# A change to a kernel

A Trainium2 kernel in raw Bass. Each change is traced through the code before it is run; then its result is given, and at the end why.

## The inputs

From the reference program:

~~~python
kernel_name = 'mk_seq_preln_d2_jaxref_r8_0d22b3'
~~~

The reference program's inputs, by name, type and shape:

~~~text
L0_attn_x: float32 [8, 512, 128]
L0_attn_Wq: float32 [128, 128]
L0_attn_Wk: float32 [128, 128]
L0_attn_Wv: float32 [128, 128]
L0_attn_Wbeta: float32 [128, 16]
L0_attn_Wg: float32 [128, 128]
L0_attn_Wout: float32 [128, 128]
L0_attn_ln_g: float32 [128]
L0_attn_ln_b: float32 [128]
L0_ffn_rw1: float32 [128, 512]
L0_ffn_rb1: float32 [512]
L0_ffn_rw2: float32 [512, 8]
L0_ffn_rb2: float32 [8]
L0_ffn_ew1: float32 [8, 128, 512]
L0_ffn_eb1: float32 [8, 512]
L0_ffn_ew2: float32 [8, 512, 128]
L0_ffn_eb2: float32 [8, 128]
L1_attn_ln_w: float32 [128]
L1_attn_ln_b: float32 [128]
L1_attn_Wq: float32 [128, 64]
L1_attn_Wk: float32 [128, 64]
L1_attn_Wv: float32 [128, 128]
L1_attn_gk_w1: float32 [128, 16]
L1_attn_gk_w2: float32 [16, 64]
L1_attn_gk_b2: float32 [64]
L1_attn_Wg: float32 [128, 128]
L1_attn_rms_w: float32 [8]
L1_attn_Wo: float32 [128, 128]
L1_attn_W1: float32 [128, 256]
L1_attn_b1: float32 [256]
L1_attn_W2: float32 [256, 128]
L1_attn_b2: float32 [128]
L1_ffn_router_w: float32 [128, 16]
L1_ffn_router_b: float32 [16]
L1_ffn_w1: float32 [16, 128, 256]
L1_ffn_b1: float32 [16, 256]
L1_ffn_w2: float32 [16, 256, 128]
L1_ffn_b2: float32 [16, 128]
~~~

## The kernel

This version passes the check below. Parts that the changes do not touch are left out, as marked.

~~~python
import concourse.bass as bass
from concourse import mybir
from contextlib import ExitStack
class Steps:
    def __init__(self, eng, sem):
        self.eng, self.sem, self.count = eng, sem, 0
    def done(self, ins):
        ins.then_inc(self.sem, 1)
        self.count += 1
        self.eng.wait_ge(self.sem, self.count)
class LoopSteps:
    def __init__(self, eng, sem, base, per_round):
        self.eng, self.sem, self.base, self.per_round, self.value = eng, sem, base, per_round, 0
    def round(self, r, earlier=0):
        self.value = r * self.per_round + (self.base + earlier)
    def done(self, ins):
        ins.then_inc(self.sem, 1)
        self.value = self.value + 1
        self.eng.wait_ge(self.sem, self.value)
def build(nc, I, out):
    f32, f16, i32, u32 = mybir.dt.float32, mybir.dt.float16, mybir.dt.int32, mybir.dt.uint32
# ... lines 22 to 24 left out
    MUL, ADD, SUB, MAX = ALU.mult, ALU.add, ALU.subtract, ALU.max
    B, T, C = I["L0_attn_x"].shape
    NT = T // 128
    TILES = B * NT
    H = 16
    D = C // H
    DK = 4
    E0, TOP0, CAP, HC0 = 8, 2, 512, 4
    ROWS = E0 * CAP
# ... lines 34 to 37 left out
    bts = bass.ts
    ctx = ExitStack()
    with ctx:
        def sb(name, shape, dt=f32):
            return ctx.enter_context(nc.sbuf_tensor(name, shape, dt))
        def sem(name):
            return ctx.enter_context(nc.semaphore(name))
        resid = sb("resid", [128, TILES, C])
        A = [sb(f"A{n}", [128, B * T]) for n in range(1, 8)]
        A1, A2, A3, A4, A5, A6, A7 = A
        scratch = sb("scratch", [128, 11 * 1024])
        def carve(k, n=1):
            return scratch[:, k * 1024:(k + n) * 1024]
        ident = sb("ident", [128, 128])
        ones = sb("ones", [128, 128])
        center = sb("center", [128, 128])
        ones16 = sb("ones16", [128, 128], f16)
        tri = sb("tri", [128, 128], f16)
        headsum = sb("headsum", [128, 240])
# ... lines 57 to 63 stand in the diff
        epsc = sb("epsc", [128, 1])
        rows = sb("rows", [76, 128])
        cols = sb("cols", [128, 76])
        brow = sb("brow", [1, 152])
        bcast = sb("bcast", [128, 152])
# ... lines 69 to 75 stand in the diff
        u_kq = sb("u_kq", [128, 2, 64])
        u_v, u_g, u_o = (sb(n, [128, 128]) for n in ("u_v", "u_g", "u_o"))
        u_gk1, u_gk2 = sb("u_gk1", [128, 16]), sb("u_gk2", [16, 64])
        u_1, u_2 = sb("u_1", [128, 256]), sb("u_2", [128, 2, C])
        u_r = sb("u_r", [128, E1])
        mb2 = sb("mb2", [E1, C])
        stats = sb("stats", [128, TILES, 6])
        mean = sb("mean", [128, TILES])
        var = sb("var", [128, TILES])
        rstd = sb("rstd", [128, TILES])
# ... lines 86 to 91 stand in the diff
        disp = nc.dram_tensor("disp", (ROWS, C), f32).ap()
        eo_rows = nc.dram_tensor("eo_rows", (ROWS, C), f32).ap()
        HEAD = 4
# ... lines 95 to 113 stand in the diff
                   "rms_mm", "rms_spread", "proj_o1", "tr11", "hid11_mm", "mlp_mm", "tr12", "lg12_mm"],
        }
        signals = {n: sem(n) for v in SIGNALS.values() for n in v}
        def S(name):
            return signals[name]
        def start_signals(eng, who):
            for n in SIGNALS[who]:
                eng.sem_inc(S(n), HEAD)
        s_x = [sem(f"x_loaded{k}") for k in range(2)]
        stage_done, s_w0, s_w, s_wm0, s_wm1, s_out = (
# ... lines 124 to 129 stand in the diff
        s_disp = [sem(f"disp_loaded{k}") for k in range(E0 // 2)]
        s_gathered = [sem(f"eo_gathered{u}") for u in range(2)]
        s_ln_high, s_log = sem("gate_ln_then_high"), sem("gate_log")
        s_routed = sem("layer1_routed")
        s_carried = sem("waits_carried")
        s_dve, s_links = sem("dve_steps"), sem("dve_loop_steps")
# ... lines 136 to 145 stand in the diff
            for b in range(2):
                body(b, b % 2, b == 0, False, 0)
            with eng.Fori(1, B // 2 - 1) as i:
                for u in range(2):
                    body(2 * i + u, u, False, False, i)
            for b in range(B - 2, B):
# ... lines 152 to 160 stand in the diff
        xd = A5[:, :].rearrange("p (n c) -> p n c", c=C)
        eo = A4[:, :].rearrange("p (n c) -> p n c", c=C)
        e0w1 = A6[:, :].rearrange("p (e h) -> p e h", e=E0)
        e0w2 = A7[:, :].rearrange("p (e i c) -> p e i c", e=E0, c=C)
        z = A1[:, :].rearrange("p (n c) -> p n c", c=C)
        v1, sg1 = A3, A4
        kq_hl = A2[:, :].bitcast(f16).rearrange("p (s n) -> p s n", s=2)
        gate = A5[:, 0:2048]
        gate_hl = A5[:, 2048:4096].bitcast(f16).rearrange("p (s n) -> p s n", s=2)
        o1 = A3
        x_hl = A2[:, :].bitcast(f16).rearrange("p (s n) -> p s n", s=2)
# ... lines 172 to 174 left out
        w2_hl = A4[:, :].bitcast(f16).rearrange("p (s n) -> p s n", s=2)
        xn = [carve(0)[:, u * 512:(u + 1) * 512].rearrange("p (n c) -> p n c", c=C) for u in range(2)]
        xT = [carve(1)[:, u * 512:(u + 1) * 512] for u in range(2)]
        def halves(k):
            return [carve(k)[:, u * 512:(u + 1) * 512] for u in range(2)]
        sgm = halves(2)
        def pair(k):
            return carve(k).rearrange("p (j t) -> p j t", j=2)
        cs = [pair(0), pair(1)]
        kk = [pair(2), pair(3)]
        decay = [pair(4), pair(5)]
# ... lines 186 to 191 stand in the diff
        sqk = halves(6)
        nrm = carve(7)
        rn = carve(8)
        hid = [carve(2 * u + 2, 2).rearrange("p (i t) -> p i t", i=4) for u in range(2)]
        cstage = carve(2)[:, 0:64].rearrange("p (n e) -> p n e", n=4)
        cT = carve(2)[0:16, 512:1024]
        g1s = carve(7)[0:16, 0:512]
        hT2 = halves(8)
        h_full = [carve(n) for n in range(2)]
        h_high = [carve(4 + n)[:, 0:512].bitcast(f16) for n in range(4)]
        h_low = [carve(4 + n)[:, 512:1024].bitcast(f16) for n in range(4)]
# ... lines 203 to 235 left out
        def _(sp):
# ... lines 237 to 275 left out
            load(u_2[:, :, :], I["L1_attn_W2"].rearrange("(i p) c -> p i c", p=128))
            load(u_r[:, :], I["L1_ffn_router_w"])
            load(mb2[:, :], I["L1_ffn_b2"])
            assert count == W_LOADS
# ... lines 280 to 286 stand in the diff
            dv, ev = (v.rearrange("(n p) c -> p n c", p=128) for v in (disp, eo_rows))
            for k in range(E0 // 2):
                sp.dma_start(xd[:, bts(k, 2 * NT), :], dv[:, bts(k, 2 * NT), :]).then_inc(s_disp[k], 16)
# ... lines 290 to 296 stand in the diff
            ov = out.rearrange("b (n p) c -> b p n c", p=128)
            for b in range(B):
                sp.wait_ge(S("m1_acc"), at((b + 1) * E1 - 1))
                sp.dma_start(ov[b], resid[:, b * NT:(b + 1) * NT, :]).then_inc(s_out, 16)
            sp.wait_ge(s_out, 16 * B)
        @block.gpsimd
        def _(pool):
            start_signals(pool, "pool")
            st = Steps(pool, s_pool)
            pool.memset(epsc[:, :], EPS)
            pool.memset(carve(10), 0.0)
            pool.memset(ident[:, :], 0.0)
            pool.memset(ones[:, :], 1.0)
            pool.memset(center[:, :], -1.0 / C)
            pool.memset(tri[:, :], 1.0)
            pool.memset(ones16[:, :], 1.0)
            pool.memset(headsum[:, :], 1.0)
# ... lines 314 to 320 stand in the diff
            sel(out=ident[:, :], in_=ident[:, :], compare_op=ALU.not_equal, fill=1.0, base=0,
                pattern=[[-1, 128]], channel_multiplier=1)
            sel(out=center[:, :], in_=center[:, :], compare_op=ALU.not_equal, fill=1.0 - 1.0 / C, base=0,
                pattern=[[-1, 128]], channel_multiplier=1)
            sel(out=tri[:, :], in_=tri[:, :], compare_op=ALU.is_gt, fill=0.0, base=0,
                pattern=[[1, 128]], channel_multiplier=-1)
            sel(out=headsum[:, :], in_=headsum[:, :], compare_op=ALU.is_ge, fill=0.0, base=112 * D,
                pattern=[[-D, 240]], channel_multiplier=1)
            sel(out=expand[:, :, :].rearrange("p b (h i) -> p b h i", i=D),
                in_=expand[:, :, :].rearrange("p b (h i) -> p b h i", i=D),
                compare_op=ALU.not_equal, fill=1.0, base=0, pattern=[[-H, B], [-1, H], [0, D]], channel_multiplier=1)
# ... lines 332 to 340 stand in the diff
                    compare_op=ALU.not_equal, fill=1.0, base=-64 * u, pattern=[[-1, DK], [-DK, H], [0, D]],
                    channel_multiplier=1)
            st.done(pool.tensor_copy(iota[:, :], iota_i[:, :]))
            sel(out=headsum[:, :], in_=headsum[:, :], compare_op=ALU.is_ge, fill=0.0, base=D - 1 - 112 * D,
# ... lines 345 to 358 stand in the diff
                    pool.tensor_tensor(prod[n % 2][:, 0, :], prod[n % 2][:, 0, :], prod[n % 2][:, 1, :],
                                       ADD).then_inc(S("r_pair"), 1)
                for b in range(B):
                    for p in range(pairs):
                        n = layer[0] + b * pairs + p
                        pool.wait_ge(S("r_coef"), at(n))
                        pool.wait_ge(S("r_scanned"), at(n, 2))
                        pool.tensor_tensor(cbuf[p % 2], cs[p % 2],
                                           v[:, bts(b, T)].unsqueeze(1).to_broadcast([128, 2, T]),
                                           MUL).then_inc(S("r_c"), 1)
# ... lines 369 to 376 stand in the diff
                pool.wait_ge(S("proj_o"), at(b, 2))
                pool.tensor_tensor(yg[u], y[u], sg0[:, bts(b, T)], MUL).then_inc(S("yg_ready"), 1)
            stage_end(pool, 4)
            pool.wait_ge(s_zeroed, 16 * (ROWS * C // (128 * 1024)))
            for b in range(B):
                pool.wait_ge(S("slots"), at(b))
                pool.wait_ge(S("xn5_kept"), at(b))
                for t in range(b * NT, (b + 1) * NT):
                    for k in range(TOP0):
                        pool.indirect_dma_start(out=disp[:, :], in_=xn5[:, t, :], in_offset=None,
                                                out_offset=bass.IndirectOffsetOnAxis(ap=slot_to[:, k, t:t + 1], axis=0),
                                                bounds_check=ROWS - 1, oob_is_err=False).then_inc(s_scattered, 16)
# ... lines 389 to 409 left out
            for b in range(B):
                xs, zs = resid[:, bts(b, NT), :], z[:, bts(b, NT), :]
                st.done(pool.tensor_tensor(xs, xs, zs, ADD))
                pool.tensor_tensor(xs, xs, bcast[:, 24:152].unsqueeze(1).to_broadcast([128, NT, C]),
                                   ADD).then_inc(S("x_b2"), 1)
# ... lines 415 to 418 left out
            for n in range(B * E1):
                pool.wait_ge(S("m1_high"), at(n))
                pool.wait_ge(S("m1_out_mm"), at(n, 4))
                pool.tensor_tensor(h_low[n % 4], h_full[n % 2], h_high[n % 4], SUB).then_inc(S("m1_low"), 1)
            pool.drain().then_inc(stage_done, 1)
        @block.scalar
        def _(act):
            A_ = nc.scalar.activation
            def norm_std(n):
                act.wait_ge(s_var, n + 1)
                A_(rstd[:, :], var[:, :], ACT.Sqrt, bias=epsc[:, 0:1]).then_inc(s_std, 1)
# ... lines 430 to 433 left out
            def xT_copy(b, u):
                act.wait_ge(S("tr1"), at(b))
                act.wait_ge(S("proj_v"), at(b, 2))
                A_(xT[u], bank(u), ACT.Copy).then_inc(S("xT1"), 1)
            def stage1(b, u, first, last, i):
                c = bts(b, T)
# ... lines 440 to 495 stand in the diff
                A_(o0[:, bts(b, T)], bank(b % 2), ACT.Copy)
                A_(sq[b % 2], bank(b % 2), ACT.Square).then_inc(S("o_sq"), 1)
            act.wait_ge(S("o_var"), at(B - 1))
            A_(nrm[0:B, 0:512], bank(2)[0:B, :], ACT.Sqrt, bias=epsc[0:B, 0:1]).then_inc(s_nrm, 1)
            norm_std(1)
            stage_end(act, 4)
            def xT5_copy(b, u):
                act.wait_ge(S("tr5"), at(b))
                A_(xT[u], bank(u), ACT.Copy).then_inc(S("xT5"), 1)
                act.wait_ge(S("xn5"), at(b))
                wait_apart(act)
                A_(xn5[:, bts(b, NT), :], xn[u], ACT.Copy).then_inc(S("xn5_kept"), 1)
            def router_hidden(b, u):
                act.wait_ge(S("lgT5_mm"), at(b, 2))
                for h in range(HC0):
                    act.wait_ge(S("hid5_mm"), at(b * HC0 + h))
                    A_(hid[u][:, h, :], bank(2 + h), ACT.Relu,
                       bias=cols[:, RB1 + h:RB1 + h + 1]).then_inc(S("hid5"), 1)
            def stage5(b, u, first, last, i):
# ... lines 515 to 518 left out
                A_(lg5_T, bank(6)[0:E0, :], ACT.Copy).then_inc(S("lg5_T"), 1)
# ... lines 520 to 531 left out
            def hidden0(e):
                act.wait_ge(S("m0_out_mm"), at(e, 2))
                for h in range(HC0):
                    n = e * HC0 + h
                    act.wait_ge(S("m0_hid_mm"), at(n))
                    A_(hid[e % 2][:, h, :], bank(2 + h), ACT.Relu,
                       bias=cols[:, EB1 + n:EB1 + n + 1]).then_inc(S("m0_hid"), 1)
# ... lines 539 to 549 left out
            def make_h(b, u):
# ... lines 551 to 553 left out
                for t in range(NT):
                    g = b * NT + t
                    last = A_(xn[u][:, t, :], z[:, g, :], ACT.Identity, scale=rstd[:, bass.ds(g, 1)],
                              bias=mean[:, bass.ds(g, 1)])
                last.then_inc(S("xn7"), 1)
            def hT_copy(b, u):
                act.wait_ge(S("tr7"), at(b))
                A_(xT[u], bank(u), ACT.Identity, scale=cols[:, LNW1:LNW1 + 1],
                   bias=cols[:, LNB1:LNB1 + 1]).then_inc(S("hT7"), 1)
            def stage7(b, u, first, last, i):
                half = slice(64 * u, 64 * u + 64)
# ... lines 565 to 580 left out
                A_(gate[half, bts(i, T)], bank(5)[half, :], ACT.Identity,
                   bias=cols[half, GKB:GKB + 1]).then_inc(S("gk_copied"), 1)
# ... lines 583 to 591 left out
            st = Steps(act, s_act)
# ... lines 593 to 622 left out
            def hT2_copy(b, u):
                act.wait_ge(S("tr11"), at(b))
                act.wait_ge(S("hid11_mm"), at(2 * b + 1, 4))
                A_(hT2[u], bank(u), ACT.Identity, scale=cols[:, LNW1:LNW1 + 1],
                   bias=cols[:, LNB1:LNB1 + 1]).then_inc(S("hT11"), 1)
            def stage11(b, u, first, last, i):
                act.wait_ge(S("mlp_mm"), at(b, 2))
                for h in range(2):
                    act.wait_ge(S("hid11_mm"), at(2 * b + h))
                    A_(hid[u][:, h, :], bank(2 + h), ACT.Gelu,
                       bias=cols[:, AB1 + h:AB1 + h + 1]).then_inc(S("hid11"), 1)
# ... lines 634 to 665 left out
            with act.Fori(0, B) as b:
                for e in range(E1):
                    n = b * E1 + e
                    act.wait_ge(S("m1_low"), at(n, 2))
                    for h in range(HC1):
                        act.wait_ge(S("m1_hid_mm"), at(n * HC1 + h))
                        A_(h_full[e % 2][:, h * T:(h + 1) * T], bank((e * HC1 + h) % 4), ACT.Gelu, scale=1.0 / SCALE,
                           bias=cols[:, MB1 + e * HC1 + h:MB1 + e * HC1 + h + 1]).then_inc(S("m1_hid"), 1)
# ... lines 674 to 682 left out
        def _(dve):
            V = nc.vector
            TT, TS, STT = V.tensor_tensor, V.tensor_scalar, V.scalar_tensor_tensor
# ... lines 686 to 689 left out
            def norm_scalars(st, n):
# ... lines 691 to 696 left out
                STT(out=var[:, :], in0=var[:, :], scalar=1.0 / C, in1=tmpb[:, :], op0=MUL, op1=ADD).then_inc(s_var, 1)
                dve.wait_ge(s_std, n + 1)
                st.done(V.reciprocal(rstd[:, :], rstd[:, :]))
            def normalise(dst, src, b):
                for t in range(NT):
                    g = b * NT + t
                    last = TS(dst(t), src[:, g, :], mean[:, bass.ds(g, 1)], rstd[:, bass.ds(g, 1)], SUB, MUL)
                return last
            start_signals(dve, "dve")
            st = Steps(dve, s_dve)
            for half in range(2):
                dve.wait_ge(s_x[half], 16 * (B // 2))
                with dve.Fori(half * (B // 4), (half + 1) * (B // 4)) as i:
                    for u in range(2):
                        tile_stats(resid, 2 * i + u).then_inc(S("stats"), 1)
            dve.wait_ge(S("stats"), at(B - 1))
# ... lines 713 to 720 stand in the diff
                normalise(lambda t: xn[u][:, t, :], src, b).then_inc(S(ready), 1)
            def stage1(b, u, first, last, i):
                c = bts(b, T)
                if there(b, 2):
                    xn_ahead(b + 2, u, resid, "tr1", "xn1")
# ... lines 726 to 763 stand in the diff
                for j in range(2):
                    last = V.tensor_tensor_scan(out=state[:, j, :], data0=decays[:, j, :], data1=cbuf[p % 2][:, j, :],
                                                initial=0.0, op0=MUL, op1=ADD)
                last.then_inc(S("r_scanned"), 1)
            def read_out(layer, n, p):
                dve.wait_ge(S("r_scanned"), at(n))
# ... lines 770 to 791 stand in the diff
                u = b % 2
                dve.wait_ge(S(proj), at(b))
                xs = dst[:, b * NT:(b + 1) * NT, :]
                TT(xs, xs, bank(5 + u).rearrange("p (n c) -> p n c", c=C), ADD).then_inc(S(added), 1)
                dve.wait_ge(S(added), at(b))
                tile_stats(dst, b).then_inc(S("stats"), 1)
            for b in range(B):
                u = b % 2
                dve.wait_ge(S("o_spread"), at(b))
                dve.wait_ge(S("yg_ready"), at(b, 2))
                TT(y[u], o0[:, bts(b, T)], bank(3 + u), MUL).then_inc(S("y_raw"), 1)
                dve.wait_ge(S("y_raw"), at(b))
                TS(y[u], y[u], cols[:, LNG:LNG + 1], cols[:, LNB:LNB + 1], MUL, ADD).then_inc(S("y_ready"), 1)
# ... lines 805 to 807 left out
            dve.wait_ge(S("stats"), at(2 * B - 1))
# ... lines 809 to 812 left out
            def route(b, u):
                links.round(b)
                dve.wait_ge(S("lg5_mm"), at(b))
                TT(lg5[u], bank(6)[:, 0:NT * E0].rearrange("p (n e) -> p n e", e=E0),
                   bcast[:, 0:E0].unsqueeze(1).to_broadcast([128, NT, E0]), ADD).then_inc(S("lg5_added"), 1)
# ... lines 818 to 973 left out
                tile_stats(resid, b).then_inc(S("stats"), 1)
# ... lines 975 to 1026 left out
            with dve.Fori(0, B) as b:
                for e in range(E1):
# ... lines 1029 to 1036 left out
                    if e == 6:
# ... lines 1038 to 1040 left out
                        TT(xs, xs, bank(7).rearrange("p (n c) -> p n c", c=C), ADD).then_inc(S("m1_bias"), 1)
                        dve.wait_ge(S("m1_bias"), at(b))
            dve.drain().then_inc(stage_done, 1)
        @block.tensor
        def _(pe):
            def mm(o, l, r, start=True, stop=True):
                return nc.tensor.matmul(o, l, r, start=start, stop=stop)
# ... lines 1048 to 1062 left out
                pe.wait_ge(S(ready), at(b))
                pe.wait_ge(S(copied), at(b, 2))
                transposes(bank(u), xn[u]).then_inc(S(done), 1)
            def stage1(b, u, first, last, i):
                if not last:
# ... lines 1068 to 1104 stand in the diff
                if p == 0:
# ... lines 1106 to 1147 stand in the diff
                pe.wait_ge(S("x_added"), at(b, 2))
                tokens_out(bank(5 + u), yg[u], w_o[:, :]).then_inc(S("proj_o"), 1)
            for b in range(B):
                pe.wait_ge(S("y_raw"), at(b, 2))
                mm(bank(3 + b % 2), spread[:, b, :], rn[0:B, 0:512]).then_inc(S("o_spread"), 1)
# ... lines 1153 to 1167 left out
            def router_hidden(b, u):
                pe.wait_ge(S("xT5"), at(b))
                for h in range(HC0):
                    pe.wait_ge(S("hid5"), at(b * HC0 + h, HC0))
                    mm(bank(2 + h), tile(w_r1, h), xT[u]).then_inc(S("hid5_mm"), 1)
# ... lines 1173 to 1250 left out
            def recur1(b, half, u, first=False, last=False):
                P = DK // 2
                for p in range(P):
                    n = b * P + (LAYER1[0] + p)
                    pe.wait_ge(S("r_scanned"), at(n, 1))
                    picked_pair(2, lambda j: pickg[:, u, 2 * p + j, :], gate_hl, half).then_inc(S("r1_e"), 1)
# ... lines 1257 to 1260 left out
                    pe.wait_ge(S("r_prod"), at(n, 1))
                    picked_pair(4, lambda j: pickg[:, 1, 2 * p + j, :], kq_hl, b).then_inc(S("r_q"), 1)
# ... lines 1263 to 1267 left out
            recur1(0, 0, 0, first=True)
            recur1(1, 0, 1)
            with pe.Fori(1, B // 2 - 1) as i:
# ... lines 1271 to 1273 left out
            recur1(B - 1, B // 2 - 1, 1, last=True)
            sum_up(LAYER1, B - 1, DK // 2 - 1, 1, DK // 2)
            stage_end(pe, 9)
            for b in range(B):
# ... lines 1278 to 1284 stand in the diff
                pe.wait_ge(S("z_added"), at(b, 2))
                tokens_out(bank(5 + u), yg[u], u_o[:, :]).then_inc(S("proj_o1"), 1)
            for b in range(B):
                pe.wait_ge(S("y1_raw"), at(b, 2))
                mm(bank(3 + b % 2), expand[:, b, :], rn[:, 0:512]).then_inc(S("rms_spread"), 1)
# ... lines 1290 to 1301 left out
            def stage11(b, u, first, last, i):
                pe.wait_ge(S("hT11"), at(b))
                for h in range(2):
                    pe.wait_ge(S("hid11"), at(2 * b + h, 2))
                    mm(bank(2 + h), tile(u_1, h), hT2[u]).then_inc(S("hid11_mm"), 1)
# ... lines 1307 to 1336 left out
            def outputs1(b, e):
# ... lines 1338 to 1340 left out
                for t in range(NT):
                    for k, (sh, sw) in enumerate(PARTS):
                        for h in range(HC1):
                            w = slice((e * HC1 + h) * 128, (e * HC1 + h) * 128 + 128)
                            part = (h_high, h_low)[sh][e % 4][:, h * T + t * 128:h * T + t * 128 + 128]
# ... lines 1346 to 1398 left out
~~~

## The check

Each version is built for the chip and then run in the instruction-level simulator with its race detector on. The run must end, and the outputs must be finite and agree with the reference within bounds. A version can fail by a data race, a semaphore race, a deadlock, NaN or inf, wrong values, a read of memory that it has not written, or a refusal by the build. The simulator fills memory that was never written with NaN and refuses most reads of bytes that still belong to an earlier tile.

## Change 1, to the kernel above

~~~diff
--- before.py
+++ after.py
@@ -57,7 +57,6 @@
         expand = sb("expand", [128, B, 128])
         meanrow = sb("meanrow", [128, 15])
         spread = sb("spread", [8, B, 128])
-        pick = sb("pick", [128, D, 128], f16)
         pickg = sb("pickg", [128, 2, DK, 128], f16)
         iota_i = sb("iota_i", [128, E1], i32)
         iota = sb("iota", [128, E1])
@@ -69,7 +68,6 @@
         LNG, LNB, RB1, EB1, LNW1, LNB1, AB1, MB1, GKB, RMSW = 0, 1, 2, 6, 38, 39, 40, 42, 74, 75
         w_q, w_k, w_v, w_g, w_o = (sb(n, [128, 128]) for n in ("w_q", "w_k", "w_v", "w_g", "w_o"))
         w_b = sb("w_b", [128, H])
-        w_brep = sb("w_brep", [128, 128])
         w_r1 = sb("w_r1", [128, 512])
         w_r2 = sb("w_r2", [128, HC0, E0])
         eb2 = sb("eb2", [E0, C])
@@ -86,6 +84,7 @@
         tmpa = sb("tmpa", [128, TILES])
         tmpb = sb("tmpb", [128, TILES])
         coef1 = sb("coef", [128, TILES, E1])
+        nr = sb("nr", [128, 3, T])
         PS = ctx.enter_context(nc.psum_tensor("PS", [128, 8, 512], f32))
         def bank(n, k=1):
             return PS[:, n, :] if k == 1 else PS[:, n:n + k, :]
@@ -95,19 +94,18 @@
         def at(n, k=0):
             return n + (HEAD + 1 - k)
         SIGNALS = {
-            "pool": ["bk_ready", "m1_low", "r_c", "r_pair", "yg_ready", "x_b2"],
-            "act": ["xT1", "q_copied", "k_copied", "beta", "sgm1", "sq_k", "q_high", "bk_high",
-                    "r_coef", "r0_decay", "r_o", "o_sq", "xT5", "hid5",
+            "pool": ["kk_pool", "r0_c", "m1_low", "r_c", "r_pair", "yg_ready", "x_b2"],
+            "act": ["xT1", "q_copied", "k_copied", "beta", "sgm1", "sq_head",
+                    "r0_decay", "r_coef", "r_o", "o_sq", "xT5", "hid5",
                     "xn5_kept", "lg5_T", "xdT", "m0_hid", "x_std", "m1_cs", "m1_cT", "m1_hid", "m1_high",
                     "xn7", "hT7", "kq_high", "v_copied7", "g1", "gk_copied", "sg_7", "o1_sq", "hT11", "hid11", "w_high",
                     "xs12", "x_high"],
-            "dve": ["stats", "xn1", "v_copied", "sg_1", "bk_in", "q_norm", "r0_kk", "r_scanned", "r_prod",
+            "dve": ["stats", "xn1", "v_copied", "sg_1", "bk_ready", "kk_dve", "r0_scanned", "r0_prod", "o_row", "r_scanned", "r_prod",
                     "y_raw", "y_ready", "x_added", "xn5", "lg5_added", "picked", "placed", "slots", "eo", "moe_added", "x_var",
                     "m1_bias", "m1_acc", "h_scalars", "kq_low",
                     "y1_raw", "yg1_ready", "z_added",
                     "xn11", "mlp_added", "xn12", "x_low", "lg12_added"],
-            "pe": ["tr1", "proj_q", "proj_k", "proj_b", "proj_g", "proj_v", "ss_k", "rk_mm", "rq_mm",
-                   "r0_bk", "r_q", "r_acc", "centred", "o_var", "o_spread", "proj_o",
+            "pe": ["tr1", "proj_q", "proj_k", "proj_b", "proj_g", "proj_v", "ss_head", "r0_acc", "r_q", "r_acc", "centred", "o_var", "o_spread", "proj_o",
                    "tr5", "hid5_mm", "lgT5_mm", "lg5_mm", "counts", "trd",
                    "m0_hid_mm", "m0_out_mm", "m1_cT_mm", "m1_hid_mm", "m1_out_mm", "m1_bias_mm",
                    "tr7", "kq_mm", "v_mm7", "g_mm7", "g1_mm", "gk_mm", "r1_k", "r1_e",
@@ -124,6 +122,8 @@
             sem(n) for n in ("stage_done", "w0_loaded", "w_loaded", "moe0_loaded", "moe1_loaded", "out_written"))
         s_const, s_colsT = sem("consts_ready"), sem("cols_transposed")
         s_nrm, s_rn = sem("norms"), sem("norm_reciprocals")
+        s_kin, s_bin, s_vqin = (sem(f"{n}_by_head") for n in ("k", "beta", "v_and_q"))
+        s_back = sem("o_by_token")
         s_diff, s_exp = sem("logits_less_largest"), sem("their_exp")
         s_eb2_mm, s_eb2 = sem("eb2_spread"), sem("eb2_copied")
         s_zeroed, s_scattered, s_eo = sem("disp_zeroed"), sem("tokens_scattered"), sem("eo_written")
@@ -136,10 +136,13 @@
         s_act = sem("act_steps8")
         s_pool = sem("pool_steps0")
         s_var, s_std = sem("token_variances"), sem("token_deviations")
-        LAYER0, LAYER1 = (0, 0), (B * D // 2, B)
+        LAYER1 = (0, 0)
+        STAGES = (0, 1, 3, 4, 5, 6, 7, 8, 9, 10, 11, 12)
+        def ended(k):
+            return 4 * (STAGES.index(k) + 1)
         def stage_end(eng, k):
             eng.drain().then_inc(stage_done, 1)
-            eng.wait_ge(stage_done, 4 * (k + 1))
+            eng.wait_ge(stage_done, ended(k))
         def wait_apart(eng):
             eng.sem_inc(s_carried, 1)
         def skewed(eng, body):
@@ -152,9 +155,12 @@
                 body(b, b % 2, False, b == B - 1, b // 2)
         def there(b, k):
             return not isinstance(b, int) or b + k < B
-        q0, k0, v0, sg0, bk0 = A1, A2, A3, A4, A5
-        q_hl = A6[:, :].bitcast(f16).rearrange("p (s n) -> p s n", s=2)
-        bk_hl = A7[:, :].bitcast(f16).rearrange("p (s n) -> p s n", s=2)
+        def by_row(v):
+            return v[:, :].rearrange("p (d t) -> p d t", t=T)
+        sg0 = A4
+        kR, qR, vR, bkR = by_row(A1), by_row(A2), by_row(A3), by_row(A5)
+        kS, qS = by_row(A6), by_row(A7)
+        beta = nr[:, 2, :]
         o0 = A1
         xn5 = A3[:, :].rearrange("p (n c) -> p n c", c=C)
         eb2_rep = A2[:, 0:E0 * C].rearrange("p (e c) -> p e c", c=C)
@@ -186,6 +192,26 @@
         cbuf = [pair(6), pair(7)]
         state = pair(8)
         prod = [pair(9), pair(10)]
+        vS, bS, qq = by_row(carve(3, 4)), by_row(carve(7, 4)), by_row(carve(3, 4))
+        c_ring = [pair(n) for n in range(3)]
+        p_ring = [pair(3), pair(4)]
+        kk_home = [by_row(A6)[:, 2 * n:2 * n + 2, :] for n in range(4)]
+        kk_home += [by_row(A7)[:, 2 * n:2 * n + 2, :] for n in range(4)]
+        kk_home += [pair(n) for n in (7, 8, 9, 10, 5, 6)]
+        HALF = D // 2
+        kk_at, kk_made, kk_reuse = {}, {}, {}
+        unused, emptied = list(range(len(kk_home))), {}
+        for i in range(D):
+            if i % 2 and i >= 3:
+                for a in range(i - 1):
+                    emptied[kk_at[a, (i - 3) // 2]] = (i - 1) * D - 1
+                    unused.append(kk_at[a, (i - 3) // 2])
+            for m in range(i // 2, HALF):
+                kk_at[i, m] = unused.pop(0)
+                kk_reuse[i, m] = emptied.get(kk_at[i, m])
+                kk_made[i, m] = sum(a > 0 for a, _ in kk_made) if i else m
+        def kk_pair(i, m):
+            return kk_home[kk_at[i, m]]
         y = halves(3)
         yg = halves(4)
         sq = halves(5)
@@ -280,7 +306,20 @@
             sp.wait_ge(s_const, 1)
             for k in range(ROWS * C // (128 * 1024)):
                 sp.dma_start(disp[bts(k, 1024), :].rearrange("(p r) c -> p (r c)", p=128), carve(10)).then_inc(s_zeroed, 16)
-            sp.wait_ge(stage_done, 4 * 4)
+            for b in range(B):
+                rows_b = slice(H * b, H * b + H)
+                sp.wait_ge(S("q_copied"), at(b))
+                sp.dma_start(qR[rows_b], qS[:, b, :]).then_inc(s_vqin, 16)
+                sp.wait_ge(S("k_copied"), at(b))
+                sp.dma_start(kR[rows_b], kS[:, b, :]).then_inc(s_kin, 16)
+                sp.wait_ge(S("beta"), at(b))
+                sp.dma_start(beta[rows_b, :], bS[0:H, b, :]).then_inc(s_bin, 16)
+                sp.wait_ge(S("v_copied"), at(b))
+                sp.dma_start(vR[rows_b], vS[:, b, :]).then_inc(s_vqin, 16)
+            sp.wait_ge(S("o_row"), at(D - 1))
+            for b in range(B):
+                sp.dma_start(o0[:, bts(b, T)], vR[H * b:H * b + H]).then_inc(s_back, 16)
+            sp.wait_ge(stage_done, ended(3))
             sp.dma_start(e0w1, I["L0_ffn_ew1"].rearrange("e c h -> c e h")).then_inc(s_wm0, 16)
             sp.dma_start(e0w2, I["L0_ffn_ew2"].rearrange("e (i p) c -> p e i c", p=128)).then_inc(s_wm0, 16)
             sp.wait_ge(s_scattered, 16 * TOP0 * TILES)
@@ -290,7 +329,7 @@
             for e in range(E0):
                 sp.wait_ge(S("eo"), at(e))
                 sp.dma_start(ev[:, bts(e, NT), :], eo[:, bts(e, NT), :]).then_inc(s_eo, 16)
-            sp.wait_ge(stage_done, 4 * 8)
+            sp.wait_ge(stage_done, ended(7))
             sp.dma_start(e1w1[:, :].rearrange("p (e h) -> p e h", e=E1), I["L1_ffn_w1"].rearrange("e c h -> c e h")).then_inc(s_wm1, 16)
             sp.dma_start(e1w2[:, :].rearrange("p (e i c) -> p e i c", e=E1, c=C),
                          I["L1_ffn_w2"].rearrange("e (i p) c -> p e i c", p=128)).then_inc(s_wm1, 16)
@@ -314,7 +353,6 @@
             pool.memset(expand[:, :, :], 0.0)
             pool.memset(meanrow[:, :], 0.0)
             pool.memset(spread[:, :, :], 0.0)
-            pool.memset(pick[:, :, :], 0.0)
             pool.iota(iota_i[:, :], pattern=[[1, E1]], base=0, channel_multiplier=0)
             st.done(pool.memset(pickg[:, :, :, :], 0.0))
             sel = pool.affine_select
@@ -332,9 +370,6 @@
             sel(out=spread[:, :, :], in_=spread[:, :, :], compare_op=ALU.not_equal, fill=1.0, base=0,
                 pattern=[[-1, B], [0, 128]], channel_multiplier=1)
             pool.memset(meanrow[:, 7:8], 1.0 / C)
-            sel(out=pick[:, :, :].rearrange("p j (h i) -> p j h i", i=D),
-                in_=pick[:, :, :].rearrange("p j (h i) -> p j h i", i=D),
-                compare_op=ALU.not_equal, fill=1.0, base=0, pattern=[[-1, D], [-D, H], [0, D]], channel_multiplier=1)
             for u in range(2):
                 sel(out=pickg[:, u, :, :].rearrange("p k (h i) -> p k h i", i=D),
                     in_=pickg[:, u, :, :].rearrange("p k (h i) -> p k h i", i=D),
@@ -345,14 +380,33 @@
                 pattern=[[D, 240]], channel_multiplier=-1).then_inc(s_const, 1)
             stage_end(pool, 0)
             stage_end(pool, 1)
-            for b in range(B):
-                c = bts(b, T)
-                pool.wait_ge(S("bk_in"), at(b))
-                pool.tensor_tensor(bk0[:, c], k0[:, c], bk0[:, c], MUL).then_inc(S("bk_ready"), 1)
-                pool.wait_ge(S("bk_high"), at(b))
-                pool.wait_ge(S("bk_ready"), at(b))
-                pool.tensor_tensor(bk_hl[:, 1, c], bk0[:, c], bk_hl[:, 0, c], SUB)
-            stage_end(pool, 2)
+            def decay_products(i, m):
+                j = max(i, 2 * m)
+                if kk_reuse[i, m] is not None:
+                    pool.wait_ge(S("r0_decay"), at(kk_reuse[i, m]))
+                pool.tensor_tensor(kk_pair(i, m)[:, j - 2 * m:2, :], kR[:, j:2 * m + 2, :],
+                                   bkR[:, i, :].unsqueeze(1).to_broadcast([128, 2 * m + 2 - j, T]),
+                                   MUL).then_inc(S("kk_pool"), 1)
+            def written(i, p):
+                n = i * HALF + p
+                if n >= 3:
+                    pool.wait_ge(S("r0_scanned"), at(2 * (n - 3) + 1))
+                pool.tensor_tensor(c_ring[n % 3], bkR[:, 2 * p:2 * p + 2, :],
+                                   vR[:, i, :].unsqueeze(1).to_broadcast([128, 2, T]), MUL).then_inc(S("r0_c"), 1)
+            pool.wait_ge(s_vqin, 16 * 2 * B)
+            pool.wait_ge(S("bk_ready"), at(0))
+            written(0, 0)
+            pool.wait_ge(S("bk_ready"), at(1))
+            for i in range(D):
+                for p in range(HALF):
+                    if (i, p) != (0, 0):
+                        written(i, p)
+                    if i < D - 1 and p % 2:
+                        ahead = list(range((i + 1) // 2, HALF))
+                        cut = (len(ahead) + 1) // 2
+                        for m in (ahead[:cut] if p == 1 else ahead[cut:]):
+                            decay_products(i + 1, m)
+            stage_end(pool, 3)
             def additions(layer, v, pairs):
                 def pair_sum(n):
                     pool.wait_ge(S("r_prod"), at(n))
@@ -369,8 +423,6 @@
                         if n > layer[0]:
                             pair_sum(n - 1)
                 pair_sum(layer[0] + B * pairs - 1)
-            additions(LAYER0, v0, D // 2)
-            stage_end(pool, 3)
             for b in range(B):
                 u = b % 2
                 pool.wait_ge(S("y_ready"), at(b))
@@ -440,56 +492,46 @@
                 if not last:
                     xT_copy(b + 1, 1 - u)
                 act.wait_ge(S("proj_q"), at(b))
-                A_(q0[:, c], bank(2), ACT.Copy).then_inc(S("q_copied"), 1)
+                A_(A7[:, c], bank(2), ACT.Copy).then_inc(S("q_copied"), 1)
                 act.wait_ge(S("proj_k"), at(b))
-                A_(k0[:, c], bank(3), ACT.Copy).then_inc(S("k_copied"), 1)
+                A_(A6[:, c], bank(3), ACT.Copy).then_inc(S("k_copied"), 1)
                 act.wait_ge(S("proj_b"), at(b))
-                A_(bk0[:, c], bank(6), ACT.Sigmoid).then_inc(S("beta"), 1)
+                if not there(b, 2):
+                    act.wait_ge(s_zeroed, 16 * (ROWS * C // (128 * 1024)))
+                A_(carve(7, 4)[0:H, c], bank(6)[0:H, :], ACT.Sigmoid).then_inc(S("beta"), 1)
                 act.wait_ge(S("proj_g"), at(b))
                 act.wait_ge(S("sg_1"), at(b, 2))
                 A_(sgm[u], bank(5), ACT.Sigmoid).then_inc(S("sgm1"), 1)
             xT_copy(0, 0)
             skewed(act, stage1)
             stage_end(act, 1)
-            for b in range(B):
-                act.wait_ge(S("ss_k"), at(b, 2))
-                A_(sq[b % 2], q0[:, bts(b, T)], ACT.Square)
-                A_(sqk[b % 2], k0[:, bts(b, T)], ACT.Square).then_inc(S("sq_k"), 1)
             act.wait_ge(s_colsT, 1)
             A_(cols[:, :], bank(6)[:, 0:76], ACT.Copy)
             A_(bcast[:, :], bank(7)[:, 0:152], ACT.Copy)
-            act.wait_ge(S("ss_k"), at(B - 1))
-            A_(nrm[:, 0:512], bank(0), ACT.Sqrt).then_inc(s_nrm, 1)
-            A_(nrm[:, 512:1024], bank(1), ACT.Sqrt).then_inc(s_nrm, 1)
-            for b in range(B):
-                c = bts(b, T)
-                act.wait_ge(S("q_norm"), at(b))
-                A_(q_hl[:, 0, c], q0[:, c], ACT.Copy).then_inc(S("q_high"), 1)
-                act.wait_ge(S("bk_ready"), at(b))
-                A_(bk_hl[:, 0, c], bk0[:, c], ACT.Copy).then_inc(S("bk_high"), 1)
-            stage_end(act, 2)
+            def squares(src, dst, part):
+                for d in part:
+                    A_(dst[:, d, :], src[:, d, :], ACT.Square).then_inc(S("sq_head"), 1)
+            act.wait_ge(s_kin, 16 * B)
+            squares(kR, bkR, range(D))
+            act.wait_ge(s_vqin, 16 * 2 * B)
+            squares(qR, qq, range(HALF))
+            act.wait_ge(S("ss_head"), at(0))
+            A_(nr[:, 0, :], bank(4), ACT.Sqrt).then_inc(s_nrm, 1)
+            squares(qR, qq, range(HALF, D))
+            act.wait_ge(S("ss_head"), at(1))
+            A_(nr[:, 1, :], bank(5), ACT.Sqrt).then_inc(s_nrm, 1)
+            for i in range(D):
+                for j in range(D):
+                    n = i * D + j
+                    a, m = min(i, j), max(i, j) // 2
+                    act.wait_ge(S("kk_pool" if a else "kk_dve"), at(kk_made[a, m]))
+                    if n >= 2:
+                        act.wait_ge(S("r0_scanned"), at(n - 2))
+                    A_(bank(n % 2), kk_pair(a, m)[:, max(i, j) % 2, :], ACT.Identity, scale=-1.0, bias=1.0).then_inc(S("r0_decay"), 1)
+            stage_end(act, 3)
             def outputs(layer, dst, b, u, pairs):
                 act.wait_ge(S("r_acc"), at(b * pairs + (layer[0] + pairs - 1)))
                 A_(dst[:, bts(b, T)], bank(6 + u), ACT.Copy).then_inc(S("r_o"), 1)
-            def decays(b, u, first):
-                for p in range(D // 2):
-                    n = b * (D // 2) + p
-                    act.wait_ge(S("r0_bk"), at(n))
-                    act.wait_ge(S("r_c"), at(n, 2))
-                    act.wait_ge(S("r0_kk"), at(n, 2))
-                    A_(cs[p % 2], bank(2 * (p % 2), 2), ACT.Copy).then_inc(S("r_coef"), 1)
-                    act.wait_ge(S("r0_kk"), at(n))
-                    act.wait_ge(S("r_scanned"), at(n, 2))
-                    A_(decay[p % 2], kk[p % 2], ACT.Identity, scale=-1.0, bias=1.0).then_inc(S("r0_decay"), 1)
-                    if p == 2 and not first:
-                        outputs(LAYER0, o0, b - 1, 1 - u, D // 2)
-            decays(0, 0, True)
-            decays(1, 1, False)
-            with act.Fori(1, B // 2) as i:
-                for u in range(2):
-                    decays(2 * i + u, u, False)
-            outputs(LAYER0, o0, B - 1, 1, D // 2)
-            stage_end(act, 3)
             for b in range(B):
                 act.wait_ge(S("centred"), at(b))
                 act.wait_ge(S("o_var"), at(b, 2))
@@ -713,8 +755,6 @@
             dve.wait_ge(s_const, 1)
             norm_scalars(st, 0)
             dve.wait_ge(s_w0, 16 * W0_LOADS)
-            V.tensor_copy(w_brep[:, :].rearrange("p (h i) -> p h i", i=D),
-                          w_b[:, :].unsqueeze(2).to_broadcast([128, H, D]))
             stage_end(dve, 0)
             def xn_ahead(b, u, src, transposed, ready):
                 dve.wait_ge(S(transposed), at(b, 2))
@@ -726,38 +766,60 @@
                 dve.wait_ge(S("sgm1"), at(b))
                 TT(sg0[:, c], bank(5), sgm[u], MUL).then_inc(S("sg_1"), 1)
                 dve.wait_ge(S("proj_v"), at(b))
-                V.tensor_copy(v0[:, c], bank(4)).then_inc(S("v_copied"), 1)
+                V.tensor_copy(carve(3, 4)[:, c], bank(4)).then_inc(S("v_copied"), 1)
             xn_ahead(0, 0, resid, "tr1", "xn1")
             xn_ahead(1, 1, resid, "tr1", "xn1")
             skewed(dve, stage1)
             stage_end(dve, 1)
-            def q_low(b):
-                c = bts(b, T)
-                dve.wait_ge(S("q_high"), at(b))
-                TT(q_hl[:, 1, c], q0[:, c], q_hl[:, 0, c], SUB)
             dve.wait_ge(s_w, 16 * W_LOADS)
             TS(u_kq[:, 1, :], u_kq[:, 1, :], float(DK) ** -0.5, None, MUL)
-            for s in range(2):
+            def inverse_norm(s):
                 dve.wait_ge(s_nrm, s + 1)
-                half = slice(512 * s, 512 * s + 512)
-                st.done(TS(nrm[:, half], nrm[:, half], 1e-12, None, MAX))
-                V.reciprocal(rn[:, half], nrm[:, half]).then_inc(s_rn, 1)
-            for b in range(B):
-                c = bts(b, T)
-                dve.wait_ge(S("rk_mm"), at(b))
-                TT(k0[:, c], k0[:, c], bank(4 + b % 2), MUL).then_inc(S("bk_in"), 1)
-                dve.wait_ge(S("rq_mm"), at(b))
-                TT(q0[:, c], q0[:, c], bank(2 + b % 2), MUL).then_inc(S("q_norm"), 1)
-                if b:
-                    q_low(b - 1)
-            q_low(B - 1)
-            stage_end(dve, 2)
-            def beta_kk(b, p):
-                n = b * (D // 2) + p
-                dve.wait_ge(S("r_coef"), at(n))
-                dve.wait_ge(S("r0_decay"), at(n, 2))
-                TT(kk[p % 2], cs[p % 2], k0[:, bts(b, T)].unsqueeze(1).to_broadcast([128, 2, T]),
-                   MUL).then_inc(S("r0_kk"), 1)
+                st.done(TS(nr[:, s, :], nr[:, s, :], 1e-12, None, MAX))
+                st.done(V.reciprocal(nr[:, s, :], nr[:, s, :]))
+            def over_rows(v, n):
+                return v.unsqueeze(1).to_broadcast([128, n, T])
+            def first_products(m):
+                TT(kk_pair(0, m), kR[:, 2 * m:2 * m + 2, :], over_rows(bkR[:, 0, :], 2),
+                   MUL).then_inc(S("kk_dve"), 1)
+            inverse_norm(0)
+            st.done(TT(kR, kR, over_rows(nr[:, 0, :], D), MUL))
+            dve.wait_ge(s_bin, 16 * B)
+            TT(bkR[:, 0:2, :], kR[:, 0:2, :], over_rows(beta, 2), MUL).then_inc(S("bk_ready"), 1)
+            dve.wait_ge(S("bk_ready"), at(0))
+            first_products(0)
+            TT(bkR[:, 2:D, :], kR[:, 2:D, :], over_rows(beta, D - 2), MUL).then_inc(S("bk_ready"), 1)
+            for m in range(1, HALF):
+                first_products(m)
+            inverse_norm(1)
+            def scanned(i, p):
+                n = i * HALF + p
+                dve.wait_ge(S("r0_c"), at(n))
+                if n >= 2:
+                    dve.wait_ge(S("r0_prod"), at(n - 2))
+                for u in range(2):
+                    dve.wait_ge(S("r0_decay"), at(2 * n + u))
+                    V.tensor_tensor_scan(out=bank(2 + 2 * (n % 2) + u), data0=bank(u), data1=c_ring[n % 3][:, u, :],
+                                         initial=0.0, op0=MUL, op1=ADD).then_inc(S("r0_scanned"), 1)
+            def read(n):
+                dve.wait_ge(S("r0_scanned"), at(2 * n + 1))
+                if n >= 2:
+                    dve.wait_ge(S("r0_acc"), at(n - 2))
+                p = n % HALF
+                TT(p_ring[n % 2], bank(2 + 2 * (n % 2), 2), qR[:, 2 * p:2 * p + 2, :], MUL).then_inc(S("r0_prod"), 1)
+            def row_out(i):
+                dve.wait_ge(S("r0_acc"), at(i * HALF + HALF - 1))
+                TT(vR[:, i, :], bank(6 + i % 2), nr[:, 1, :], MUL).then_inc(S("o_row"), 1)
+            for i in range(D):
+                for p in range(HALF):
+                    scanned(i, p)
+                    if i or p:
+                        read(i * HALF + p - 1)
+                    if i and p == 1:
+                        row_out(i - 1)
+            read(D * HALF - 1)
+            row_out(D - 1)
+            stage_end(dve, 3)
             def scan(layer, n, p, decays):
                 dve.wait_ge(S("r_c"), at(n))
                 dve.wait_ge(S("r_prod"), at(n, 1))
@@ -770,22 +832,6 @@
                 dve.wait_ge(S("r_q"), at(n))
                 dve.wait_ge(S("r_acc"), at(n, 2))
                 TT(prod[p % 2], bank(4, 2), state, MUL).then_inc(S("r_prod"), 1)
-            def recur0(b, last):
-                for p in range(D // 2):
-                    n = b * (D // 2) + p
-                    if p < D // 2 - 1:
-                        beta_kk(b, p + 1)
-                    elif not last:
-                        beta_kk(b + 1, 0)
-                    dve.wait_ge(S("r0_decay"), at(n))
-                    scan(LAYER0, n, p, decay[p % 2])
-                    read_out(LAYER0, n, p)
-            dve.wait_ge(s_zeroed, 16 * (ROWS * C // (128 * 1024)))
-            beta_kk(0, 0)
-            with dve.Fori(0, B - 1) as b:
-                recur0(b, False)
-            recur0(B - 1, True)
-            stage_end(dve, 3)
             dve.wait_ge(s_nrm, 3)
             V.reciprocal(rn[0:B, 0:512], nrm[0:B, 0:512]).then_inc(s_rn, 1)
             def add_projection(b, dst, proj, added):
@@ -1068,37 +1114,39 @@
                     transpose_ahead(b + 1, 1 - u, "xn1", "xT1", "tr1")
                 pe.wait_ge(S("xT1"), at(b))
                 for n, w, free, done in ((2, w_q, "q_copied", "proj_q"), (3, w_k, "k_copied", "proj_k"),
-                                         (6, w_brep, "beta", "proj_b"), (5, w_g, "sg_1", "proj_g"),
+                                         (6, w_b, "beta", "proj_b"), (5, w_g, "sg_1", "proj_g"),
                                          (4, w_v, "v_copied", "proj_v")):
                     pe.wait_ge(S(free), at(b, 1))
-                    mm(bank(n), w[:, :], xT[u]).then_inc(S(done), 1)
+                    mm(bank(n)[0:H, :] if w is w_b else bank(n), w[:, :], xT[u]).then_inc(S(done), 1)
             transpose_ahead(0, 0, "xn1", "xT1", "tr1")
             skewed(pe, stage1)
             stage_end(pe, 1)
             pe.wait_ge(s_w, 16 * W_LOADS)
             nc.tensor.transpose(bank(6)[:, 0:76], rows[:, :], ident[0:76, 0:76])
             mm(bank(7)[:, 0:152], ones[0:1, :], brow[:, :]).then_inc(s_colsT, 1)
-            for b in range(B):
-                window = headsum[:, 112 - H * b:240 - H * b]
-                pe.wait_ge(S("sq_k"), at(b))
-                mm(bank(0), window, sq[b % 2], start=b == 0, stop=b == B - 1)
-                mm(bank(1), window, sqk[b % 2], start=b == 0, stop=b == B - 1).then_inc(S("ss_k"), 1)
-            pe.wait_ge(s_rn, 2)
-            for b in range(B):
-                pe.wait_ge(S("bk_in"), at(b, 2))
-                mm(bank(4 + b % 2), expand[:, b, :], rn[:, 512:1024]).then_inc(S("rk_mm"), 1)
-                pe.wait_ge(S("q_norm"), at(b, 2))
-                mm(bank(2 + b % 2), expand[:, b, :], rn[:, 0:512]).then_inc(S("rq_mm"), 1)
-            stage_end(pe, 2)
+            def square_sums(dst, src, earlier):
+                for d in range(D):
+                    pe.wait_ge(S("sq_head"), at(earlier + d))
+                    last = mm(bank(dst), ident[:, :], src[:, d, :], start=d == 0, stop=d == D - 1)
+                last.then_inc(S("ss_head"), 1)
+            square_sums(4, bkR, 0)
+            square_sums(5, qq, D)
+            for i in range(D):
+                for p in range(HALF):
+                    n = i * HALF + p
+                    pe.wait_ge(S("r0_prod"), at(n))
+                    if p == 0 and i >= 2:
+                        pe.wait_ge(S("o_row"), at(i - 2))
+                    for u in range(2):
+                        last = mm(bank(6 + i % 2), ident[:, :], p_ring[n % 2][:, u, :],
+                                  start=p == 0 and u == 0, stop=p == HALF - 1 and u == 1)
+                    last.then_inc(S("r0_acc"), 1)
+            stage_end(pe, 3)
             def picked_pair(dst, weights, src, b):
                 for j in range(2):
                     for s in range(2):
                         last = mm(bank(dst + j), weights(j), src[:, s, bts(b, T)], start=s == 0, stop=s == 1)
                 return last
-            def beta_k(b, p):
-                n = b * (D // 2) + p
-                pe.wait_ge(S("r_coef"), at(n, 2))
-                picked_pair(2 * (p % 2), lambda j: pick[:, 2 * p + j, :], bk_hl, b).then_inc(S("r0_bk"), 1)
             def sum_up(layer, b, p, u, pairs):
                 n = b * pairs + (layer[0] + p)
                 pe.wait_ge(S("r_pair"), at(n))
@@ -1106,42 +1154,18 @@
                     pe.wait_ge(S("r_o"), at(b + layer[1], 2))
                 mm(bank(6 + u), ident[:, :], prod[p % 2][:, 0, :], start=p == 0,
                    stop=p == pairs - 1).then_inc(S("r_acc"), 1)
-            def recur0(b, u, first=False, last=False):
-                P = D // 2
-                for p in range(P):
-                    n = b * P + p
-                    pe.wait_ge(S("r_prod"), at(n, 1))
-                    picked_pair(4, lambda j: pick[:, 2 * p + j, :], q_hl, b).then_inc(S("r_q"), 1)
-                    if p < P - 2:
-                        beta_k(b, p + 2)
-                    elif not last:
-                        beta_k(b + 1, p + 2 - P)
-                    if p:
-                        sum_up(LAYER0, b, p - 1, u, P)
-                    elif not first:
-                        sum_up(LAYER0, b - 1, P - 1, 1 - u, P)
-            beta_k(0, 0)
-            beta_k(0, 1)
-            recur0(0, 0, first=True)
-            recur0(1, 1)
-            with pe.Fori(1, B // 2 - 1) as i:
-                for u in range(2):
-                    recur0(2 * i + u, u)
-            recur0(B - 2, 0)
-            recur0(B - 1, 1, last=True)
-            sum_up(LAYER0, B - 1, D // 2 - 1, 1, D // 2)
-            stage_end(pe, 3)
             def variance(b):
                 pe.wait_ge(S("o_sq"), at(b))
                 mm(bank(2)[0:B, :], meanrow[:, 7 - b:15 - b], sq[b % 2],
                    start=b == 0, stop=b == B - 1).then_inc(S("o_var"), 1)
             for b in range(B):
                 pe.wait_ge(S("o_sq"), at(b, 2))
+                pe.wait_ge(s_back, 16 * B)
                 mm(bank(b % 2), center[:, :], o0[:, bts(b, T)]).then_inc(S("centred"), 1)
                 if b:
                     variance(b - 1)
             variance(B - 1)
-            pe.wait_ge(s_rn, 3)
+            pe.wait_ge(s_rn, 1)
             def project0(b):
                 u = b % 2
                 pe.wait_ge(S("yg_ready"), at(b))
@@ -1278,7 +1302,7 @@
                 pe.wait_ge(S("o1_sq"), at(b))
                 mm(bank(0), headsum[:, 112 - H * b:240 - H * b], sq[b % 2],
                    start=b == 0, stop=b == B - 1).then_inc(S("rms_mm"), 1)
-            pe.wait_ge(s_rn, 4)
+            pe.wait_ge(s_rn, 2)
             def project1(b):
                 u = b % 2
                 pe.wait_ge(S("yg1_ready"), at(b))
~~~

### Trace

**Step 1, the hunks in order.**
- Allocation: `pick` (2048 B) and `w_brep` (512 B) go; `nr` [128,3,T] (6144 B) comes.
- Signals: ten names go, nine come, plus `s_kin`, `s_bin`, `s_vqin`, `s_back`; `bk_ready` moves to dve.
- Stages: `LAYER1=(0,0)`, `STAGES` without 2, `ended(k)`.
- Views: kR=A1, qR=A2, vR=A3, bkR=A5, kS=A6, qS=A7; vS and qq=carve 3..6, bS=carve 7..10; rings and a 14-place kk table.
- sp: 32 regrouping DMAs, eight returning ones.
- pool, act, dve, pe: stages 2 and 3 replaced by an unrolled 8x8 recurrence; later `s_rn` waits drop from 3, 4 to 1, 2.

**Step 2, sizes.** B=8, T=512, C=128, D=8, H=16, HALF=4. `brow` of 152 splits at 8 and 24, so E1=16. Printed SBUF per partition: A1..A7 114688, scratch 45056, resid 16384, making 176128. From `ident` to `epsc`: 13440. rows, cols, brow, bcast: 2032. Layer-0 weights without w_brep: 5312. The `u_` tensors with mb2: 4992. stats and five [128,32] tensors: 1408. coef1: 2048. nr: 6144. The total is 211504. The Trainium skill's SBUF page gives about 208 KiB usable, so about 1,300 B remain. Lines 203 to 235 are left out and might allocate; the printed allocations fit.

**Step 3, is stage 1 safe with its new destinations?** xn, xT and sgm use carve 0, 1, 2; v goes to carve 3..6 and beta to 7..10. Carve 10 is still the zero source for four DMAs. Beta for b=6 and 7 lands there, and `not there(b, 2)` is true exactly for these, so act waits `s_zeroed` at 64. sp issues the zeroing before its regrouping waits, so there is no cycle. `w_b` is [128,16] and the output `bank(6)[0:H, :]` is 16 partitions: legal.

**Step 4, the DMAs.** Channel order is h*8+d, as the old pick pattern had it. Source `qS[:, b, :]` walks 128 partitions by 512; destination `qR[rows_b]` walks 16 partitions, 8 rows, 512. Both hold 65536 elements in one order, and each later destination step stays inside its partition, as the partition rule requires. The shapes differ in rank; whether the builder minds is not stated by the Trainium skill. sp waits `at(b)` on each producer. q and v share `s_vqin`, but every wait is for the full 256, so partial completions cannot satisfy it. `s_kin` and `s_bin` are also awaited only at 128.

**Step 5, norms.** act waits `s_kin`, squares kR into bkR, eight `sq_head`. PE waits at(0)..at(7) and sums into bank 4. qq overlays vS: could a square overwrite v before its DMA reads it? `act.wait_ge(s_vqin, 16 * 2 * B)` precedes the q squares. PE waits at(8)..at(15) for bank 5. `s_nrm` reaches 1 and 2. DVE rewrites bkR only after `s_nrm` 1, hence after PE has read the squares. Both in-place steps on nr use `st.done`, and so does the kR scaling. Beta is guarded by `s_bin`.

**Step 6, the kk table by hand.**
- i=0: homes 0..3. i=1: homes 4..7, made 0..3. i=2: homes 8, 9, 10, made 4..6.
- i=3 frees homes 0 and 4 at decay 15, takes 11, 12, 13, made 7..9.
- i=4 takes 0 and 4, made 10, 11. i=5 frees 1, 5, 8, 11 at 31, takes 1 and 5, made 12, 13.
- i=6 takes 8, made 14; i=7 takes 11, made 15.

Pair (a,0) is last read at n=9 and (a,1) at n=27 or earlier in row 3, so 15 and 31 cover them. Pool makes row i+1 at p=1 and p=3 of row i: row 1 gives m=0,1 then 2,3, the same order as `kk_made`. For (1,0), `j - 2 * m` is 1 and only slot 1 is written. Is slot 0 ever read? Only max(i,j)=0 would need it, with min 1: impossible.

**Step 7, do the homes overlay live bytes?** A6: DVE writes after the `s_kin` chain. A7: pool waits `s_vqin`. Carve 7..10: pool waits `bk_ready`, which follows `s_bin`; the zero DMAs precede it through act's wait. Carve 5 and 6 hold qq: pool reaches row 3's pairs in row 2, where `written` waits for scans that DVE issues after `inverse_norm(1)`, hence after `ss_head` 1. p_ring in carve 3, 4 is written after the same point.

**Step 8, the recurrence.** Trip n=0: pool fills c_ring[0]; act fills banks 0 and 1 with decays 0 and 1; the scan writes banks 2 and 3. n=1 writes banks 4 and 5, which act's Sqrt has finished reading. Decay n waits scan n-2, the last reader of that bank. Middle, n=17: c_ring[2] needs scan 29, the second of pair 14. read(16) waits `r0_acc` at(14), protecting p_ring[0]. Last, n=31: decays 62 and 63, scans 62 and 63, read(31), then row_out(7). Each scan has one PSUM tensor input and a fp32 output; so does each product.

**Step 9, can it lock?** Pool at (5,2), made in row 4 after written n=17, waits decay 31. That decay needs scan 29, already passed. PE at row i waits `o_row` i-2, which DVE posts in row i-1 after p=1. read(n) waits acc n-2 only. No cycle appears.

**Step 10, banks 6 and 7.** cols and bcast are read by act before its decays, and PE's first accumulation follows prod 0, which follows them. Rows alternate banks; row_out waits for the group's last matmul, and PE's next start in that bank waits `o_row`. vR[:, i] is overwritten after all of row i's c products are consumed.

**Step 11, arithmetic.** 1 - k_max * beta*k_min is the old decay, symmetric in i and j. c is beta*k_j*v_i, output is the sum over j of q_j times state, and q's inverse norm is applied once in `row_out`.

**Step 12, the tail.** The return DMAs wait `o_row` at(7), after every kR reader; PE waits `s_back` 128 before the centring matmul. `ended(3)`=12 matches three stage ends on four engines, `ended(7)`=28. Shared signals now start from zero, matching `LAYER1`; for n=0, at(0,1)=4 is the head count. `s_nrm` still reaches 3, and `s_rn` becomes 1 then 2. Uses of these in left-out lines cannot be checked.

**Step 13, weighing.** No printed line gives a fault. The riskiest new access is the overwriting of vS by qq, closed by the full wait on `s_vqin`. Residual doubt lies in the unequal DMA shapes and the narrow SBUF margin. The forecast is a pass.

Verdict before the run: it passes the check (chance of passing: 80 in 100).

### Result

The version passed the check. It also gave the right result on a Trainium2 chip.

## Why change 1 passed

A near version deadlocked:

~~~text
DeadlockException: Deadlock detected!
simulate(): machine quiescent with 6 timeline(s) still parked — deadlock:
  Core 0: PE waits for DVE, DVE waits for PE.
  The program has branches, so an instruction said to be still to come may never run.
  Core 0: PE is stuck at I-7089 (EventSemaphore, just before kernel.py:1093): norm_reciprocals (Sem228) is 1 and must be >= 3. DVE I-5400 (Reciprocal, kernel.py:999) would add 1, but comes 691 instructions after I-3817, where DVE is stuck.
[cut]
~~~

From that version to this one:

~~~diff
--- before.py
+++ after.py
@@ -1166,5 +1166,5 @@
                     variance(b - 1)
             variance(B - 1)
-            pe.wait_ge(s_rn, 3)
+            pe.wait_ge(s_rn, 1)
             def project0(b):
                 u = b % 2
@@ -1303,5 +1303,5 @@
                 mm(bank(0), headsum[:, 112 - H * b:240 - H * b], sq[b % 2],
                    start=b == 0, stop=b == B - 1).then_inc(S("rms_mm"), 1)
-            pe.wait_ge(s_rn, 4)
+            pe.wait_ge(s_rn, 2)
             def project1(b):
                 u = b % 2
~~~

The count of `s_rn` is where this rewrite could most easily break. The change removes two increments, `V.reciprocal(rn[:, half], nrm[:, half]).then_inc(s_rn, 1)` for `s` 0 and 1, because the inverse norms now live in `nr` and use `st.done`. What stays is `V.reciprocal(rn[0:B, 0:512], nrm[0:B, 0:512]).then_inc(s_rn, 1)`, which is now the first increment. So PE needs `pe.wait_ge(s_rn, 1)` before `o_spread`, and 2 in layer 1. `s_nrm` still receives three increments up to this point, so its wait for 3 stands.

The near version differs only in those two waits and still asked for 3 and 4. Its message says `norm_reciprocals` "is 1 and must be >= 3". The next Reciprocal that adds 1, I-5400, lies 691 instructions beyond I-3817, where DVE is stuck on PE. That is likely `dve.wait_ge(S("o_spread"), at(b))`, since PE issues `o_spread` only after its own wait; the message does not name the signal. The wait for 4 was never reached (not run).

The rule comes from the code and the message: a wait threshold must not exceed the increments that can occur before it, and it must still count the increment that it waits for. The old kernel had the two extra increments, so 3 and 4 were right there.

The trace in hindsight. The forecast was right. Step 12 decided it: "`s_rn` becomes 1 then 2" is the count that the near version got wrong, while "`s_nrm` still reaches 3" holds in both versions. The step gave both counts in one sentence and did not list the removed increments. Its second `s_rn` increment rests on left-out lines. Recounted and correct: 211504 bytes, the kk homes and reuse at decays 15 and 31, and 12 and 28 for `ended`. The pass settles for the build the doubts over the unequal DMA shapes and the SBUF margin; the correct chip run settles them on the chip as well.

To carry over. When a change removes increments of a semaphore that later stages still use, recount every later wait on it against the increments that remain before that wait, across all engines.
